# A change to a kernel

A Trainium2 kernel in raw Bass for eight cores. Each change is traced through the code before it is run; then its result is given, and at the end why.

## The inputs

From the reference program:

~~~python
kernel_name = 'mk_seq_preln_d1_jaxref_2048_6dfbfe'
def setup_inputs(seed: int = 0):
    np.random.seed(seed)
    _w = jnp.asarray
    def _L0_attn_setup():
        import jax, jax.numpy as jnp
        import numpy as np
        IN_FEATURES = 2048
        HEAD_NUM = 64
        D = IN_FEATURES // HEAD_NUM
        SCALE = float(np.sqrt(D))
        key = jax.random.key(seed)
        ks = jax.random.split(key, 9)
        F = IN_FEATURES
        x = jax.random.normal(ks[0], (4, 1024, F), dtype=jnp.float32)
        w = lambda k: jax.random.normal(k, (F, F), dtype=jnp.float32) * 0.02
        b = lambda k: jax.random.normal(k, (F,), dtype=jnp.float32) * 0.01
        return {'x': x, 'Wq': w(ks[1]), 'bq': b(ks[2]), 'Wk': w(ks[3]), 'bk': b(ks[4]), 'Wv': w(ks[5]), 'bv': b(ks[6]), 'Wo': w(ks[7]), 'bo': b(ks[8])}
    _L0_attn_in = _L0_attn_setup()
    def _L0_ffn_setup():
        import jax, jax.numpy as jnp
        import numpy as np
        DIM = 2048
        HID = 5632
        ZERO_POINT = 128.0
        def _qlinear(x, wq, scale):
            W = (wq.astype(jnp.float32) - ZERO_POINT) * scale[:, None]
            return jnp.einsum('bsd,hd->bsh', x, W)
        key = jax.random.key(seed)
        ks = jax.random.split(key, 7)
        B, S = (4, 2048)
        sg = jax.random.uniform(ks[1], (HID,)) * (0.02 / np.sqrt(DIM)) + 0.0001
        su = jax.random.uniform(ks[3], (HID,)) * (0.02 / np.sqrt(DIM)) + 0.0001
        sd = jax.random.uniform(ks[5], (DIM,)) * (0.02 / np.sqrt(HID)) + 0.0001
        return {'x': jax.random.normal(ks[0], (B, S, DIM), dtype=jnp.float32), 'wq_gate': jax.random.randint(ks[2], (HID, DIM), 0, 256, dtype=jnp.int32), 's_gate': sg, 'wq_up': jax.random.randint(ks[4], (HID, DIM), 0, 256, dtype=jnp.int32), 's_up': su, 'wq_down': jax.random.randint(ks[6], (DIM, HID), 0, 256, dtype=jnp.int32), 's_down': sd}
    _L0_ffn_in = _L0_ffn_setup()
    _d = {
        "L0_attn_x": _L0_attn_in["x"],
        "L0_attn_Wq": _L0_attn_in["Wq"],
        "L0_attn_bq": _L0_attn_in["bq"],
        "L0_attn_Wk": _L0_attn_in["Wk"],
        "L0_attn_bk": _L0_attn_in["bk"],
        "L0_attn_Wv": _L0_attn_in["Wv"],
        "L0_attn_bv": _L0_attn_in["bv"],
        "L0_attn_Wo": _L0_attn_in["Wo"],
        "L0_attn_bo": _L0_attn_in["bo"],
        "L0_ffn_wq_gate": _L0_ffn_in["wq_gate"],
        "L0_ffn_s_gate": _L0_ffn_in["s_gate"],
        "L0_ffn_wq_up": _L0_ffn_in["wq_up"],
        "L0_ffn_s_up": _L0_ffn_in["s_up"],
        "L0_ffn_wq_down": _L0_ffn_in["wq_down"],
        "L0_ffn_s_down": _L0_ffn_in["s_down"],
    }
    _x0 = _d["L0_attn_x"]
    _d["L0_attn_x"] = jax.random.normal(jax.random.fold_in(jax.random.key(seed), 1), (2, 4096, 2048), dtype=_x0.dtype)
    del _x0
    return _d
~~~

## The kernel

This version passes the check below. Parts that the changes do not touch are left out, as marked.

~~~python
import math
import numpy as np
import concourse.bass as bass
import concourse.mybir as mybir
from concourse.bass_utils import run_bass_kernel_spmd
F32 = mybir.dt.float32
BF16 = mybir.dt.bfloat16
I32 = mybir.dt.int32
AF = mybir.ActivationFunctionType
ALU = mybir.AluOpType
AX = mybir.AxisListType
D = 2048
HID = 5632
NH = 32
NP = 16
TB = 4096
TO = 1024
INVS = 1.0 / math.sqrt(32.0)
EPS = 1e-5
NHC = 44
GRP = 8
NB = 32 * NP
# ... lines 23 to 37 left out
VORD = [[i for part in ORDER0 for (w, i, _) in part if w == "v"]] + \
       [[i for (w, i, _) in ORDER1 if w == "v"]] * (NP - 1)
# ... lines 40 to 45 left out
for _p in range(NP):
# ... lines 47 to 54 left out
EV0 = [0]
for (_, _w, _) in GR:
    EV0.append(EV0[-1] + EVAC[_w])
NG = len(GR)
# ... lines 59 to 61 left out
def target(b):
# ... lines 63 to 65 left out
    if w == NP - 1:
        return (NP - 1) * PER - LATE + min(LATE, 10 * (x + 1))
    return w * PER - LATE + (PER * (x + 1) + 31) // 32
def ends(order, done_by, slots):
    out = [[] for _ in range(slots)]
    done = x = 0
    for (p, w, i, sides) in order:
        for k in range(SIZE[w]):
            for (s, j) in sides:
                if s == k:
                    done += 1
                    while done_by(x) < done:
                        x += 1
                    out[x].append((p,) + side(j))
            done += 1
            while done_by(x) < done:
# ... lines 82 to 84 left out
def quota0(tt):
    if tt < 4:
        return 0
    g = tt // 4 - 1
    return sum(matmuls(o) for o in ORDER0[:g]) + (matmuls(ORDER0[g]) * (tt % 4 + 1) + 3) // 4
ENDS = ends([(p, w, i, s) for p in range(1, NP) for (w, i, s) in ORDER1], target, NB)
ENDS0 = ends([(0, w, i, s) for o in ORDER0[:7] for (w, i, s) in o], quota0, 32)
assert all(b % 32 <= 30 for b in range(NB) for g in ENDS[b] if g[1] == "t")
LASTG = [GIX[(p, w, i)] for p in range(NP) for (w, i) in (("q", 1), ("k", 7), ("v", 7))]
GROUPS = [list(range(g0, min(g0 + GRP, NHC))) for g0 in range(0, NHC, GRP)]
def build():
    nc = bass.Bass("TRN2", target_bir_lowering=False)
    xb = nc.dram_tensor("xb", [TB, D], F32, kind="ExternalInput")
    wq = nc.dram_tensor("wq", [16, 128, D], F32, kind="ExternalInput")
    wk = nc.dram_tensor("wk", [16, 128, D], F32, kind="ExternalInput")
    wv = nc.dram_tensor("wv", [16, 128, D], F32, kind="ExternalInput")
    wo = nc.dram_tensor("wo", [4, 128, 16 * 512], F32, kind="ExternalInput")
    bq = nc.dram_tensor("bq", [D], F32, kind="ExternalInput")
    bk = nc.dram_tensor("bk", [D], F32, kind="ExternalInput")
    bv = nc.dram_tensor("bv", [D], F32, kind="ExternalInput")
    bo = nc.dram_tensor("bo", [D], F32, kind="ExternalInput")
    wg = nc.dram_tensor("wg", [NHC, D, 128], I32, kind="ExternalInput")
    wu = nc.dram_tensor("wu", [NHC, D, 128], I32, kind="ExternalInput")
    wd = nc.dram_tensor("wd", [NHC, 128, D], I32, kind="ExternalInput")
    sg = nc.dram_tensor("sg", [HID], F32, kind="ExternalInput")
    su = nc.dram_tensor("su", [HID], F32, kind="ExternalInput")
    sd = nc.dram_tensor("sd", [D], F32, kind="ExternalInput")
# ... lines 112 to 117 stand in the diff
        a = off[0] if at is None else at
        t = nc.alloc_sbuf_tensor_at(name, shape, dtype, offset=a)
        if at is None:
            per = mybir.dt.size(dtype)
            for s in shape[1:]:
                per *= s
            off[0] = a + ((per + 31) // 32) * 32
        return t
    identb = alloc("identb", [128, 128], BF16)
    identf = alloc("identf", [128, 128], F32)
    swapf = alloc("swapf", [128, 128], F32)
    onesd = alloc("onesd", [128, 128], BF16)
    biasB = [alloc("biasB0", [128, 2], F32), alloc("biasB1", [128, 2], F32)]
    bqs = alloc("bqs", [128, 16], F32)
    bks = alloc("bks", [128, 16], F32)
    bvs = alloc("bvs", [128, 16], F32)
    kqm = alloc("kqm", [128, 12], F32)
    kmx = alloc("kmx", [128, 2], F32)
    qmx = alloc("qmx", [128, 2], F32)
    nprod = alloc("nprod", [128, 2], F32)
    nbig = alloc("nbig", [128, 2], F32)
    nlog = alloc("nlog", [128, 2], F32)
    nroot = alloc("nroot", [128, 2], F32)
    stat = [alloc("stat0", [128, 24], F32), alloc("stat1", [128, 24], F32)]
# ... lines 142 to 147 stand in the diff
    epst = alloc("epst", [128, 1], F32)
    n128 = alloc("n128", [128, 1], F32)
    neg1 = alloc("neg1", [128, 1], F32)
    P_END = off[0]
    R1 = ((P_END + 63) // 64) * 64
    R2 = R1 + 32768
    R3 = R2 + 32768
    FL = R3 + 65536
    lnxT = alloc("lnxT", [128, 16 * TB], BF16, at=R1)
    off[0] = FL
    kk, vv, qq, pt, wb = [None] * 2, [None] * 2, [None] * 2, [None] * 2, [None] * 2
    VC = 64 + 32 * 192
    kk[0] = alloc("kk0", [128, TB], BF16)
    vv[0] = alloc("vv0", [128, VC], BF16)
    wb[0] = alloc("wb0", [128, D], BF16)
# ... lines 163 to 165 left out
    qq[0] = [alloc("qq00", [128, TO], BF16), alloc("qq01", [128, TO], BF16)]
    LA = off[0]
    kk[1] = alloc("kk1", [128, TB], BF16)
    pt[0] = alloc("pt0", [128, 2 * TO], BF16)
    pt[1] = alloc("pt1", [128, 2 * TO], BF16)
    vv[1] = alloc("vv1", [128, VC], BF16)
    qq[1] = [alloc("qq10", [128, TO], BF16), alloc("qq11", [128, TO], BF16)]
    LB = off[0]
    avs = alloc("avs", [128, TO], F32)
    rcp = alloc("rcp", [128, 512], F32)
    fst = alloc("fst", [128, TO], BF16)
    assert off[0] <= 229344, off[0]
    xst = [alloc("xst%d" % i, [128, D], F32, at=LA + 8192 * i) for i in range(3)]
    lnst = [alloc("lnst%d" % i, [128, D], BF16, at=LA + 24576 + 4096 * i) for i in range(2)]
    assert LA + 32768 <= LB
# ... lines 181 to 213 stand in the diff
    kq4 = kqm[:, 8:12].rearrange("p (h g) -> p h g", g=2)
    def weight(p, w):
        n = 3 * p + "qkv".index(w)
        return (wb[0], wb[1], wv0)[n] if n < 3 else wb[(n - 3) % 2]
    def wload(p, w):
        n = 3 * p + "qkv".index(w)
        return d_w[n % 3], 16 * (n // 3 + 1)
    from contextlib import ExitStack
    ctx = ExitStack()
    def sem(name):
        return ctx.enter_context(nc.semaphore(name))
    g_set, g_ident, d_rows, p_rows, a_cols = (sem(n) for n in ("g_set", "g_ident", "d_rows", "p_rows", "a_cols"))
    d_x = [sem("d_x0"), sem("d_x1"), sem("d_x2")]
    v_st, v_ag, a_lnv, a_rs, v_nm, a_ln = (sem(n) for n in ("v_st", "v_ag", "a_lnv", "a_rs", "v_nm", "a_ln"))
    p_lt, v_lt, a_lt = sem("p_lt"), sem("v_lt"), sem("a_lt")
    d_w = [sem("d_w0"), sem("d_w1"), sem("d_w2")]
    p_mm, v_ev, g_sq, g_one = sem("p_mm"), sem("v_ev"), sem("g_sq"), sem("g_one")
    d_v = [sem("d_v0"), sem("d_v1")]
# ... lines 232 to 243 stand in the diff
        def turn_values(p, g):
            n, s = GIX[(p, "v", g)], VORD[p].index(g) % 2
            e.wait_ge(v_ev, EV0[n + 1])
            if g == VORD[p][0]:
                e.wait_ge(g_one, min(p, 1) + 1)
            e.dma_start_transpose(out=vch[p % 2][:, 4 * g:4 * g + 4, 0:128],
                                  in_=vts[s][:, :]).then_inc(d_v[s], 16)
        turned = 0
        for g in range(32):
            if g >= 3:
                e.wait_ge(a_ln, g - 2)
            e.dma_start(out=xst[g % 3][:, :], in_=xb[g * 128:(g + 1) * 128, :]).then_inc(d_x[g % 3], 16)
            if g >= 11 and g % 4 == 3:
                turn_values(0, turned)
                turned += 1
        for g in range(turned, 8):
            turn_values(0, g)
        for w in range(NP):
            if w >= 1:
                for g in VORD[w][4:]:
                    turn_values(w, g)
                e.wait_ge(v_fn, 8 * w)
                e.dma_start(out=featd[w - 1], in_=fst[:, :]).then_inc(d_f, 16)
            if w + 1 < NP:
                for g in VORD[w + 1][:4]:
# ... lines 269 to 283 stand in the diff
                        in_=wg[hc].rearrange("(c p) x -> p c x", p=128)).then_inc(d_g[hc % 2], 16)
# ... lines 285 to 296 stand in the diff
    def gpsimd(e):
        def load_weight(p, w):
            n = 3 * p + "qkv".index(w)
            if n >= 3:
                e.wait_ge(p_mm, LASTG[n - 2 if n >= 5 else n - 3] + 1)
            e.dma_start(out=weight(p, w)[:, :], in_=WT[w][p]).then_inc(wload(p, w)[0], 16)
        def square(p, x):
            i = NORM0[x]
            if i < 8:
                e.wait_ge(v_ev, EV0[GIX[(p, "k", i % 4 + 4)] + 1])
                src_ = kk[p % 2][:, (i // 4) * 2048 + (i % 4) * 512:(i // 4) * 2048 + (i % 4 + 1) * 512]
            else:
                e.wait_ge(v_ev, EV0[GIX[(p, "q", i % 2)] + 1])
                src_ = qq[p % 2][(i - 8) // 2][:, (i % 2) * 512:(i % 2 + 1) * 512]
            if x >= 2:
                e.wait_ge(p_mm, GIX[(p, "n", NORM0[x - 2])] + 1)
            elif p >= 1:
                e.wait_ge(p_mm, GIX[(p - 1, "n", NORM0[x + 10])] + 1)
            e.tensor_tensor(out=sq[x % 2][:, :], in0=src_, in1=src_, op=ALU.mult).then_inc(g_sq, 1)
        for t_, val in ((identb[:, :], 0.0), (identf[:, :], 0.0), (swapf[:, :], 0.0),
                        (epst[:, :], EPS), (n128[:, :], -128.0), (neg1[:, :], -1.0),
# ... lines 318 to 320 left out
        for dst, src in ((ldst[0:16, 0:128], bq), (ldst[32:48, 0:128], bk), (ldst[64:80, 0:128], bv),
                         (lds2[0:44, 0:128], sg), (lds2[64:108, 0:128], su)):
            e.dma_start(out=dst, in_=src.ap().rearrange("(a c) -> a c", c=128)).then_inc(d_rows, 16)
        e.affine_select(out=identb[:, :], in_=identb[:, :], compare_op=ALU.not_equal, fill=1.0,
# ... lines 325 to 337 left out
            e.wait_ge(g_set, 10 + r // 32)
        e.memset(vv[0][:, :], 1.0).then_inc(g_one, 1)
        load_weight(1, "q")
        for x in range(12):
            square(0, x)
        load_weight(1, "k")
        e.wait_ge(p_lt, 64)
        e.memset(vv[1][:, :], 1.0).then_inc(g_one, 1)
        for p in range(1, NP):
            load_weight(p, "v")
            for x in range(10):
                square(p, x)
            if p + 1 < NP:
                load_weight(p + 1, "q")
            for x in range(10, 12):
# ... lines 353 to 388 stand in the diff
        def empty(p, w, i):
            n = GIX[(p, w, i)]
            ps = bkf(BANK[n])
            e.wait_ge(p_mm, n + 1)
            if w == "q":
                for h in range(2):
                    for r in (0, 64):
                        e.tensor_scalar(out=qq[p % 2][h][r:r + 64, i * 512:(i + 1) * 512],
                                        in0=ps[h * 64:(h + 1) * 64, :],
                                        scalar1=bqs[h * 64:(h + 1) * 64, p:p + 1], scalar2=INVS,
                                        op0=ALU.add, op1=ALU.mult).then_inc(v_ev, 1)
            elif w == "k":
                for h in range(2):
                    e.tensor_scalar(out=half(p, h, i), in0=ps[h * 64:(h + 1) * 64, :],
                                    scalar1=bks[h * 64:(h + 1) * 64, p:p + 1], scalar2=None,
                                    op0=ALU.add).then_inc(v_ev, 1)
            elif w == "v":
                s, k = VORD[p].index(i) % 2, 4 * p + VORD[p].index(i) // 2
                if k >= 1:
                    e.wait_ge(d_v[s], 16 * k)
                e.tensor_scalar(out=vts[s][:, :], in0=ps, scalar1=bvs[:, p:p + 1], scalar2=None,
                                op0=ALU.add).then_inc(v_ev, 1)
            elif w == "n":
                if i == NORM0[0] and p >= 1:
                    e.wait_ge(v_mx, 2 * p)
                e.reduce_max(out=kqm[:, i:i + 1], in_=ps, axis=AX.X).then_inc(v_ev, 1)
                if i == NORM0[11]:
                    e.wait_ge(v_ev, EV0[n + 1])
# ... lines 417 to 421 left out
                    if p >= 1:
                        e.wait_ge(v_ev, EV0[GIX[(p - 1, "t", 0)] + 1])
                    e.tensor_tensor(out=nprod[:, :], in0=kmx[:, :], in1=qmx[:, :],
                                    op=ALU.mult).then_inc(v_pr, 1)
            else:
# ... lines 427 to 429 left out
                e.tensor_tensor(out=nbig[:, :], in0=ps[:, 0:2], in1=nprod[:, :],
                                op=ALU.max).then_inc(v_ev, 1)
        for s in range(34):
            if s < 32:
# ... lines 434 to 436 left out
                for i in range(4):
                    e.bn_stats(out=stat[s % 2][:, 6 * i:6 * i + 6],
# ... lines 439 to 443 left out
                e.bn_aggr(out=mv[s % 2][:, :], in_=stat[s % 2][:, :]).then_inc(v_ag, 1)
            if 1 <= s <= 32:
# ... lines 446 to 450 left out
                e.scalar_tensor_tensor(out=negmr[g % 2][:, :], in0=mv[g % 2][:, 0:1], scalar=-1.0,
                                       in1=rstd[g % 2][:, :], op0=ALU.mult,
                                       op1=ALU.mult).then_inc(v_nm, 1)
            if s >= 2:
                g = s - 2
                e.wait_ge(p_lt, 2 * g + 1)
                e.tensor_copy(out=lnx4[:, 0:8, g * 128:(g + 1) * 128],
                              in_=bkb(2 * (g % 2)).rearrange("p (c t) -> p c t", t=128)).then_inc(v_lt, 1)
# ... lines 459 to 465 left out
        def copy_out(d):
            e.wait_ge(p_av, 16 * (d + 1))
            if d >= 1:
                e.wait_ge(v_fn, 4 * d)
            e.tensor_copy(out=avs[:, :], in_=bkf(4, 2)).then_inc(v_av, 1)
        def divide(d, k):
# ... lines 472 to 475 left out
            e.wait_ge(v_av, d + 1)
            if x >= 2:
                e.wait_ge(v_fn, x - 1)
            e.reciprocal(out=r, in_=avs[n0:n0 + 64, c:c + 256]).then_inc(v_rc, 1)
            e.wait_ge(v_rc, x + 1)
            if p == NP - 1:
                dst = featsT[f0:f0 + 64, p * TO + c:p * TO + c + 256]
            else:
                dst = fst[f0:f0 + 64, c:c + 256]
                if p >= 1:
                    e.wait_ge(d_f, 16 * p)
            e.tensor_tensor(out=dst, in0=avs[f0:f0 + 64, c:c + 256], in1=r,
                            op=ALU.mult).then_inc(v_fn, 1)
        for b in range(NB):
            w, x = b // 32, b % 32
            if b >= 16 and b % 16 == 0:
                copy_out(b // 16 - 1)
            for (p, kind, i) in ENDS[b]:
# ... lines 494 to 536 stand in the diff
                e.wait_ge(p_u, hc + 1)
                e.wait_ge(a_si, hc + 1)
                e.scalar_tensor_tensor(out=gub[:, jj * 1024:(jj + 1) * 1024], in0=bkf(2, 2),
                                       scalar=suc[:, hc:hc + 1], in1=gsil[:, :], op0=ALU.mult,
                                       op1=ALU.mult).then_inc(v_gu, 1)
            for it in range(16):
                qt, fh = it // 2, it % 2
                r = res[:, qt * D + fh * 1024:qt * D + (fh + 1) * 1024]
                e.wait_ge(p_d, gi * 16 + it + 1)
                if gi >= 1:
                    e.wait_ge(v_d, (gi - 1) * 16 + it + 1)
# ... lines 548 to 564 stand in the diff
                e.wait_ge(a_nr, p)
            e.activation(out=nlog[:, :], in_=nbig[:, :], func=AF.Ln, bias=0.0,
                         scale=1.0).then_inc(a_nl, 1)
            e.wait_ge(a_nl, p + 1)
            if p >= 1:
                e.wait_ge(a_bb, p)
            e.activation(out=nroot[:, :], in_=nlog[:, :], func=AF.Exp, bias=0.0,
                         scale=0.5).then_inc(a_nr, 1)
            e.wait_ge(a_nr, p + 1)
            if p >= 2:
                e.wait_ge(a_ex, 64 * (p - 1))
            e.activation(out=biasB[p % 2][:, :], in_=nroot[:, :], func=AF.Identity, bias=neg1[:, :],
                         scale=-1.0).then_inc(a_bb, 1)
        e.wait_ge(p_rows, 2)
        e.activation(out=bqs[:, :], in_=bkf(0)[:, 0:16], func=AF.Copy, bias=0.0,
                     scale=INVS).then_inc(a_cols, 1)
        for dst, src in ((bks, bkf(0)[:, 32:48]), (bvs, bkf(0)[:, 64:80]), (sgc, bkf(2)[:, 0:NHC]),
                         (suc, bkf(2)[:, 64:64 + NHC])):
            e.copy(out=dst[:, :], in_=src).then_inc(a_cols, 1)
        e.wait_ge(a_cols, 5)
        e.wait_ge(g_set, 8)
        for s in range(34):
            if s < 32:
# ... lines 588 to 590 left out
                e.activation(out=lnv[s % 2][:, :], in_=mv[s % 2][:, 1:2], func=AF.Ln, bias=epst[:, :],
                             scale=1.0).then_inc(a_lnv, 1)
# ... lines 593 to 596 left out
                e.activation(out=rstd[s % 2][:, :], in_=lnv[s % 2][:, :], func=AF.Exp, bias=0.0,
                             scale=-0.5).then_inc(a_rs, 1)
            if 1 <= s <= 32:
# ... lines 600 to 604 left out
                e.activation(out=lnst[g % 2][:, :], in_=xst[g % 3][:, :], func=AF.Identity,
                             bias=negmr[g % 2][:, :], scale=rstd[g % 2][:, :]).then_inc(a_ln, 1)
            if s >= 2:
                g = s - 2
                e.wait_ge(p_lt, 2 * g + 2)
                e.copy(out=lnx4[:, 8:16, g * 128:(g + 1) * 128],
                       in_=bkb(2 * (g % 2) + 1).rearrange("p (c t) -> p c t", t=128)).then_inc(a_lt, 1)
        bias(0)
        for b in range(NB):
            w, x = b // 32, b % 32
            if x == 0:
                e.wait_ge(a_bb, w + 1)
            for qh in range(2):
                i = 2 * b + qh
                e.wait_ge(p_qk, i + 1)
                if b >= 2:
                    e.wait_ge(p_av, b - 1)
                e.activation(out=pt[b % 2][:, qh * TO:(qh + 1) * TO], in_=bkf(2 * qh, 2), func=AF.Exp,
# ... lines 623 to 648 stand in the diff
            e.activation(out=gsil[:, :], in_=bkf(0, 2), func=AF.Silu, bias=0.0,
                         scale=sgc[:, hc:hc + 1]).then_inc(a_si, 1)
    def tensor(e):
        e.wait_ge(g_ident, 2)
        e.wait_ge(d_rows, 80)
        e.transpose(bkf(0)[:, 0:128], ldst[:, :], identf[:, :]).then_inc(p_rows, 1)
        e.transpose(bkf(2)[:, 0:128], lds2[:, :], identf[:, :]).then_inc(p_rows, 1)
        def group(p, w, i):
            n = GIX[(p, w, i)]
            if PREV[n] is not None:
                e.wait_ge(v_ev, EV0[PREV[n] + 1])
            return bkf(BANK[n])
        def norm(p, i):
            x = NORM0.index(i)
# ... lines 663 to 666 left out
            e.matmul(ps, onesd[:, :], sq[x % 2][:, :], start=True, stop=True).then_inc(p_mm, 1)
        def swap(p):
# ... lines 669 to 672 left out
            e.matmul(ps[:, 0:2], swapf[:, :], nprod[:, :], start=True, stop=True).then_inc(p_mm, 1)
        def produce(p, order):
            for (w, i, sides) in order:
                if w == "t":
                    swap(p)
                    yield
                    continue
# ... lines 680 to 686 left out
                for fi in range(16):
                    for (step, s) in sides:
                        if step == fi and s == "t":
                            swap(p)
                            yield
                        elif step == fi:
                            norm(p, s)
                            yield
                    m = e.matmul(ps, wt[:, fi * 128:(fi + 1) * 128],
                                 lnxT[:, fi * TB + i * 512:fi * TB + (i + 1) * 512],
                                 start=(fi == 0), stop=(fi == 15))
                    if fi == 15:
                        m.then_inc(p_mm, 1)
                    yield
        def produce_all():
            for p in range(1, NP):
# ... lines 703 to 707 left out
        for tt in range(32):
            e.wait_ge(a_ln, tt + 1)
            if tt == 0:
                e.wait_ge(a_cols, 5)
            if tt >= 2:
                e.wait_ge(v_lt, tt - 1)
                e.wait_ge(a_lt, tt - 1)
            for hf in range(2):
                for j in range(8):
                    fi = 8 * hf + j
                    t = e.transpose(bkb(2 * (tt % 2) + hf)[:, j * 128:(j + 1) * 128],
                                    lnst[tt % 2][:, fi * 128:(fi + 1) * 128], identb[:, :])
                t.then_inc(p_lt, 1)
            if tt >= 4:
                g, k = tt // 4 - 1, tt % 4
                if k == 0:
                    part = produce(0, ORDER0[g])
                go(part, quota0(tt) - quota0(tt - 1))
        go(produce(0, ORDER0[7]), matmuls(ORDER0[7]))
        def scores(b):
# ... lines 728 to 732 left out
            if x == 0:
                e.wait_ge(v_ev, EV0[GIX[(w, "k", 7)] + 1])
                e.wait_ge(v_ev, EV0[GIX[(w, "q", 1)] + 1])
            for qh in range(2):
                if b >= 1:
                    e.wait_ge(a_ex, 2 * (b - 1) + qh + 1)
                for th in range(2):
                    r = 64 * th
                    c = h * 2048 + j * 128
                    t = e.matmul(bkf(2 * qh + th), kk[w % 2][r:r + 64, c:c + 128],
# ... lines 743 to 745 left out
        def weighted(b):
            w, x = b // 32, b % 32
            h, j = x // 16, x % 16
            e.wait_ge(a_ex, 2 * b + 2)
            if h == 0 and j % 4 == 0:
                for g in (j // 4, 4 + j // 4):
                    k = VORD[w].index(g)
                    e.wait_ge(d_v[k % 2], 16 * (4 * w + k // 2 + 1))
            if j == 0 and b >= 16:
                e.wait_ge(v_av, b // 16)
            for th in range(2):
                c = 192 * (j + 16 * th) + 128 * h
                for qh in range(2):
                    t = e.matmul(bkf(4 + qh), vv[w % 2][:, c:c + 128],
                                 pt[b % 2][:, qh * TO + th * 512:qh * TO + (th + 1) * 512],
                                 start=(j == 0 and th == 0), stop=(j == 15 and th == 1))
            t.then_inc(p_av, 1)
        part = produce_all()
        for b in range(NB):
            scores(b)
            if b >= 1:
# ... lines 767 to 828 stand in the diff
                        t = e.matmul(bkf(pb + nh),
                                     gub[:, jj * 1024 + qt * 128:jj * 1024 + (qt + 1) * 128],
                                     wdb[:, c0:c0 + 512], start=(jj == 0), stop=(jj == len(grp) - 1))
                t.then_inc(p_d, 1)
    with nc.Block() as blk:
        blk.sync(sync)
        blk.gpsimd(gpsimd)
        blk.vector(vector)
        blk.scalar(scalar)
        blk.tensor(tensor)
    ctx.close()
    return nc
def prep_inputs(L0_attn_x, L0_attn_Wq, L0_attn_bq, L0_attn_Wk, L0_attn_bk,
                L0_attn_Wv, L0_attn_bv, L0_attn_Wo, L0_attn_bo,
# ... lines 843 to 849 left out
    shared = {
        "wq": slab16(L0_attn_Wq), "wk": slab16(L0_attn_Wk), "wv": slab16(L0_attn_Wv),
        "wo": c(wo_.transpose(2, 1, 0, 3).reshape(4, 128, 16 * 512)),
# ... lines 853 to 856 left out
        "wg": c(np.asarray(L0_ffn_wq_gate, np.int32).T.reshape(D, NHC, 128).transpose(1, 0, 2)),
        "wu": c(np.asarray(L0_ffn_wq_up, np.int32).T.reshape(D, NHC, 128).transpose(1, 0, 2)),
        "wd": c(np.asarray(L0_ffn_wq_down, np.int32).T.reshape(NHC, 128, D)),
# ... lines 860 to 864 left out
    for core in range(8):
        b, q = core // 4, core % 4
        m = dict(shared)
        m["xb"] = c(np.roll(x[b], -TO * q, axis=0))
        in_maps.append(m)
    return in_maps
def kernel(**inputs):
    in_maps = prep_inputs(**inputs)
    nc = build()
    res = run_bass_kernel_spmd(nc, in_maps, core_ids=list(range(8)))
    outs = [np.asarray(res.results[i]["out"], dtype=np.float32) for i in range(8)]
    return np.concatenate(outs, axis=0).reshape(2, TB, D)
~~~

## The check

Each version is built for the chip and then run in the instruction-level simulator with its race detector on. The run must end, and the outputs must be finite and agree with the reference within bounds. A version can fail by a data race, a semaphore race, a deadlock, NaN or inf, wrong values, a read of memory that it has not written, or a refusal by the build. The simulator fills memory that was never written with NaN and refuses most reads of bytes that still belong to an earlier tile.

## Change 1, to the kernel above

~~~diff
--- before.py
+++ after.py
@@ -112,6 +112,7 @@
     out = nc.dram_tensor("out", [TO, D], F32, kind="ExternalOutput")
     WT = {"q": wq, "k": wk, "v": wv}
     featd = nc.dram_tensor("featd", [NP, 128, TO], BF16)
+    wob = nc.dram_tensor("wob", [4, 128, 16 * 512], BF16)
     PB = 16512
     off = [PB]
     def alloc(name, shape, dtype, at=None):
@@ -142,6 +143,7 @@
     mv = [alloc("mv0", [128, 2], F32), alloc("mv1", [128, 2], F32)]
     rstd = [alloc("rstd0", [128, 1], F32), alloc("rstd1", [128, 1], F32)]
     negmr = [alloc("negmr0", [128, 1], F32), alloc("negmr1", [128, 1], F32)]
+    nmean = [alloc("nmean0", [128, 1], F32), alloc("nmean1", [128, 1], F32)]
     lnv = [alloc("lnv0", [128, 1], F32), alloc("lnv1", [128, 1], F32)]
     sgc = alloc("sgc", [128, NHC], F32)
     suc = alloc("suc", [128, NHC], F32)
@@ -181,33 +183,37 @@
     wv0 = alloc("wv0", [128, D], BF16, at=LB)
     ldst = alloc("ldst", [128, 128], F32, at=LB + 4096)
     lds2 = alloc("lds2", [128, 128], F32, at=LB + 4096 + 512)
+    G1 = FL
     featsT = alloc("featsT", [128, 16 * TO], BF16, at=R2)
     res = alloc("res", [128, 8 * D], F32, at=R3)
     owbf = [alloc("owbf0", [128, 16 * 512], BF16, at=R1),
             alloc("owbf1", [128, 16 * 512], BF16, at=R1 + 16384),
-            alloc("owbf2", [128, 16 * 512], BF16, at=FL),
-            alloc("owbf3", [128, 16 * 512], BF16, at=FL + 40960)]
-    bob = alloc("bob", [128, D], F32, at=FL + 16384)
-    assert FL + 24576 <= LA
-    ln2xT = alloc("ln2xT", [128, 16 * TO], BF16, at=R1)
-    gub = alloc("gub", [128, GRP * TO], BF16, at=R2)
-    ln2st = alloc("ln2st", [128, 4 * D], BF16, at=R2 + 16384)
-    wdbA = alloc("wdbA", [128, 4 * D], BF16, at=R2 + 16384)
-    wgi = [alloc("wgi0", [128, D], I32, at=FL),
-           alloc("wgi1", [128, D], I32, at=FL + 8192)]
-    wui = [alloc("wui0", [128, D], I32, at=FL + 16384),
-           alloc("wui1", [128, D], I32, at=FL + 24576)]
-    wdi = alloc("wdi", [128, D], I32, at=FL + 32768)
-    wgb = alloc("wgb", [128, D], BF16, at=FL + 40960)
-    wub = alloc("wub", [128, D], BF16, at=FL + 45056)
-    wdbB = alloc("wdbB", [128, 4 * D], BF16, at=FL + 49152)
-    sdb = alloc("sdb", [128, D], F32, at=FL + 65536)
-    gsil = alloc("gsil", [128, TO], BF16, at=FL + 73728)
+            alloc("owbf2", [128, 16 * 512], BF16, at=G1),
+            alloc("owbf3", [128, 16 * 512], BF16, at=G1 + 16384)]
+    ln2xT = alloc("ln2xT", [128, 16 * TO], BF16, at=R2)
+    ln2st = [alloc("ln2st0", [128, D], BF16, at=LA + 24576),
+             alloc("ln2st1", [128, D], BF16, at=LA + 28672)]
+    bob = alloc("bob", [128, D], F32, at=LB)
+    gub = alloc("gub", [128, GRP * TO], BF16, at=R1)
+    wdbA = alloc("wdbA", [128, 4 * D], BF16, at=R1 + 16384)
+    wdbB = alloc("wdbB", [128, 4 * D], BF16, at=G1)
+    sdb = alloc("sdb", [128, D], F32, at=G1 + 16384)
+    wdi = alloc("wdi", [128, D], I32, at=G1 + 24576)
+    gsil = alloc("gsil", [128, TO], BF16, at=G1 + 32768)
+    wgi = [alloc("wgi0", [128, D], I32, at=LA),
+           alloc("wgi1", [128, D], I32, at=LA + 24576)]
+    wui = [alloc("wui0", [128, D], I32, at=LA + 8192),
+           alloc("wui1", [128, D], I32, at=LB)]
+    wgb = alloc("wgb", [128, D], BF16, at=LA + 16384)
+    wub = alloc("wub", [128, D], BF16, at=LA + 20480)
+    assert G1 + 34816 <= LA and LA + 32768 <= LB and LB + 8192 <= 229344
     PSA = nc.alloc_psum_tensor("PSA", [128, 4096], F32)
     def bkf(b, n=1):
         return PSA[:, b * 512:(b + n) * 512]
     def bkb(b, n=1):
         return PSA[:, b * 512:(b + n) * 512].bitcast(BF16)
+    ln2x3 = ln2xT.ap().rearrange("p (c t) -> p c t", t=TO)
+    fts3 = featsT.ap().rearrange("p (a t) -> p a t", t=TO)
     lnx4 = lnxT.ap().rearrange("p (c t) -> p c t", t=TB)
     vch = [t[:, 64:VC].rearrange("p (c x) -> p c x", x=192) for t in vv]
     kq8 = kqm[:, 0:8].rearrange("p (h g) -> p h g", g=4)
@@ -232,12 +238,14 @@
     v_mx, v_pr, a_nl, a_nr, a_bb = (sem(n) for n in ("v_mx", "v_pr", "a_nl", "a_nr", "a_bb"))
     p_qk, a_ex, p_av, v_av, v_rc, v_fn, d_f, d_ft = (
         sem(n) for n in ("p_qk", "a_ex", "p_av", "v_av", "v_rc", "v_fn", "d_f", "d_ft"))
-    d_res, d_bo, v_bo, p_o, v_o = (sem(n) for n in ("d_res", "d_bo", "v_bo", "p_o", "v_o"))
+    d_wc, d_bo, v_bo, p_o, v_o = (sem(n) for n in ("d_wc", "d_bo", "v_bo", "p_o", "v_o"))
+    d_res = [sem("d_res%d" % i) for i in range(8)]
     d_wo = [sem("d_wo%d" % i) for i in range(4)]
-    w_st, w_ag, b_lnv, b_rs, w_nm, b_ln, p_l2, v_l2 = (
-        sem(n) for n in ("w_st", "w_ag", "b_lnv", "b_rs", "w_nm", "b_ln", "p_l2", "v_l2"))
-    d_sd = sem("d_sd")
+    w_st, w_ag, w_nm, b_lnv, b_rs, b_sh, b_ln, p_l2, v_l2, b_l2 = (
+        sem(n) for n in ("w_st", "w_ag", "w_nm", "b_lnv", "b_rs", "b_sh", "b_ln", "p_l2", "v_l2", "b_l2"))
+    d_sd, d_dn = sem("d_sd"), sem("d_dn")
     d_g = [sem("d_g0"), sem("d_g1")]
+    d_u = [sem("d_u0"), sem("d_u1")]
     a_gw, a_uw, v_dw, p_g, p_u, a_si, v_gu, p_d, v_d, d_out = (
         sem(n) for n in ("a_gw", "a_uw", "v_dw", "p_g", "p_u", "a_si", "v_gu", "p_d", "v_d", "d_out"))
     def sync(e):
@@ -269,15 +277,24 @@
                     turn_values(w + 1, g)
         e.wait_ge(p_mm, NG)
         e.wait_ge(v_ev, EV0[NG])
+        e.wait_ge(p_av, 32 * (NP - 1))
+        for s in range(2):
+            e.wait_ge(d_v[s], 16 * 4 * NP)
+        e.wait_ge(d_f, 16 * (NP - 1))
+        e.dma_start(out=fts3[:, 0:NP - 1, :],
+                    in_=featd.ap().rearrange("a p t -> p a t")[:, 0:NP - 1, :]).then_inc(d_ft, 16)
+        e.wait_ge(d_wc, 64)
+        for f in range(4):
+            e.dma_start(out=owbf[f][:, :], in_=wob[f]).then_inc(d_wo[f], 16)
         for i in range(8):
             e.dma_start(out=res[:, i * D:(i + 1) * D],
-                        in_=xb[i * 128:(i + 1) * 128, :]).then_inc(d_res, 16)
-        e.wait_ge(d_f, 16 * (NP - 1))
-        for p in range(NP - 1):
-            e.dma_start(out=featsT[:, p * TO:(p + 1) * TO], in_=featd[p]).then_inc(d_ft, 16)
-        e.wait_ge(p_o, 32)
-        e.wait_ge(v_bo, 8)
+                        in_=xb[i * 128:(i + 1) * 128, :]).then_inc(d_res[i], 16)
+        e.wait_ge(p_av, NB)
+        e.wait_ge(a_ex, 2 * NB)
         for hc in range(NHC):
+            if hc == 1:
+                e.wait_ge(p_l2, 16)
+                e.wait_ge(v_bo, 8)
             if hc >= 2:
                 e.wait_ge(a_gw, hc - 1)
             e.dma_start(out=wgi[hc % 2].ap().rearrange("p (c x) -> p c x", x=128),
@@ -285,12 +302,14 @@
             if hc >= 2:
                 e.wait_ge(a_uw, hc - 1)
             e.dma_start(out=wui[hc % 2].ap().rearrange("p (c x) -> p c x", x=128),
-                        in_=wu[hc].rearrange("(c p) x -> p c x", p=128)).then_inc(d_g[hc % 2], 16)
+                        in_=wu[hc].rearrange("(c p) x -> p c x", p=128)).then_inc(d_u[hc % 2], 16)
+            if hc == 0:
+                e.wait_ge(p_o, 32)
             if hc >= 1:
                 e.wait_ge(v_dw, hc)
-            e.dma_start(out=wdi[:, :], in_=wd[hc][:, :]).then_inc(d_g[hc % 2], 16)
-        e.wait_ge(v_d, 16 * len(GROUPS))
+            e.dma_start(out=wdi[:, :], in_=wd[hc][:, :]).then_inc(d_dn, 16)
         for i in range(8):
+            e.wait_ge(v_d, 16 * (len(GROUPS) - 1) + 2 * i + 2)
             e.dma_start(out=out[i * 128:(i + 1) * 128, :],
                         in_=res[:, i * D:(i + 1) * D]).then_inc(d_out, 16)
         e.wait_ge(d_out, 128)
@@ -353,36 +372,16 @@
                 square(p, x)
             if p + 1 < NP:
                 load_weight(p + 1, "k")
-        e.wait_ge(p_mm, NG)
-        e.wait_ge(v_ev, EV0[NG])
-        e.wait_ge(p_av, 32 * (NP - 1))
+            if p <= 4:
+                e.dma_start(out=wob[p - 1].rearrange("p (a b) -> p a b", b=D),
+                            in_=wo[p - 1].rearrange("p (a b) -> p a b", b=D)).then_inc(d_wc, 16)
+        e.wait_ge(v_fn, 4 * NH)
         e.dma_start(out=bob[:, :],
                     in_=bo.ap().unsqueeze(0).partition_broadcast(128)).then_inc(d_bo, 16)
-        def load_wo(f):
-            e.dma_start(out=owbf[f].ap().rearrange("p (a b) -> p a b", b=D),
-                        in_=wo[f].rearrange("p (a b) -> p a b", b=D)).then_inc(d_wo[f], 16)
-        for f in range(3):
-            load_wo(f)
-        e.wait_ge(p_av, NB)
-        load_wo(3)
-        e.wait_ge(v_bo, 8)
-        e.wait_ge(v_o, 32)
+        e.wait_ge(p_o, 32)
         e.dma_start(out=sdb[:, :],
                     in_=sd.ap().unsqueeze(0).partition_broadcast(128)).then_inc(d_sd, 16)
     def vector(e):
-        def ln_stats(src, st, ag, nm, g):
-            if g >= 1:
-                e.wait_ge(nm, g)
-            for i in range(4):
-                e.bn_stats(out=stat[0][:, 6 * i:6 * i + 6],
-                           in_=src[:, 512 * i:512 * (i + 1)]).then_inc(st, 1)
-            e.wait_ge(st, 4 * (g + 1))
-            e.bn_aggr(out=mv[0][:, :], in_=stat[0][:, :]).then_inc(ag, 1)
-        def ln_shift(rs, ag, nm, g):
-            e.wait_ge(rs, g + 1)
-            e.wait_ge(ag, g + 1)
-            e.scalar_tensor_tensor(out=negmr[0][:, :], in0=mv[0][:, 0:1], scalar=-1.0,
-                                   in1=rstd[0][:, :], op0=ALU.mult, op1=ALU.mult).then_inc(nm, 1)
         def half(p, h, g):
             r, c = (g // 4) * 64, h * 2048 + (g % 4) * 512
             return kk[p % 2][r:r + 64, c:c + 512]
@@ -494,43 +493,55 @@
                 empty(p, kind, i)
             if b >= 16 and 1 <= b % 16 <= 4:
                 divide(b // 16 - 1, b % 16 - 1)
-            if w == NP - 1 and 22 <= x < 30:
-                i = x - 22
-                if i == 0:
-                    e.wait_ge(d_res, 128)
-                    e.wait_ge(d_bo, 16)
-                e.tensor_add(res[:, i * D:(i + 1) * D], res[:, i * D:(i + 1) * D],
-                             bob[:, :]).then_inc(v_bo, 1)
         copy_out(NH - 1)
         for k in range(4):
             divide(NH - 1, k)
-        for fob in range(4):
-            for qt in range(8):
-                i = fob * 8 + qt
+        def add_bias(qt):
+            e.wait_ge(d_res[qt], 16)
+            e.tensor_add(res[:, qt * D:(qt + 1) * D], res[:, qt * D:(qt + 1) * D],
+                         bob[:, :]).then_inc(v_bo, 1)
+        def keep2(qt):
+            e.wait_ge(p_l2, 2 * qt + 1)
+            e.tensor_copy(out=ln2x3[:, 0:8, qt * 128:(qt + 1) * 128],
+                          in_=bkb(6).rearrange("p (c t) -> p c t", t=128)).then_inc(v_l2, 1)
+        e.wait_ge(d_bo, 16)
+        add_bias(0)
+        for qt in range(8):
+            s = qt % 2
+            e.wait_ge(v_bo, qt + 1)
+            for fob in range(4):
                 r = res[:, qt * D + fob * 512:qt * D + (fob + 1) * 512]
-                e.wait_ge(p_o, i + 1)
-                e.wait_ge(v_bo, 8)
-                e.scalar_tensor_tensor(out=r, in0=bkf(qt % 2), scalar=0.0, in1=r, op0=ALU.add,
+                e.wait_ge(p_o, 4 * qt + fob + 1)
+                e.scalar_tensor_tensor(out=r, in0=bkf(fob), scalar=0.0, in1=r, op0=ALU.add,
                                        op1=ALU.add).then_inc(v_o, 1)
-        e.wait_ge(v_o, 32)
-        for tt in range(8):
-            b4 = tt // 4
-            ln_stats(res[:, tt * D:(tt + 1) * D], w_st, w_ag, w_nm, tt)
-            ln_shift(b_rs, w_ag, w_nm, tt)
-            if tt % 4 == 3:
-                for fi in range(16):
-                    e.wait_ge(p_l2, b4 * 16 + fi + 1)
-                    e.tensor_copy(out=ln2xT[:, fi * 1024 + b4 * 512:fi * 1024 + (b4 + 1) * 512],
-                                  in_=bkb(4 + fi % 2)[:, 0:512]).then_inc(v_l2, 1)
+                if qt >= 2 and fob == 0:
+                    e.wait_ge(w_ag, qt - 1)
+                e.wait_ge(v_o, 4 * qt + fob + 1)
+                e.bn_stats(out=stat[s][:, 6 * fob:6 * fob + 6], in_=r).then_inc(w_st, 1)
+            e.wait_ge(w_st, 4 * (qt + 1))
+            if qt >= 2:
+                e.wait_ge(b_lnv, qt - 1)
+                e.wait_ge(w_nm, qt - 1)
+            e.bn_aggr(out=mv[s][:, :], in_=stat[s][:, :]).then_inc(w_ag, 1)
+            e.wait_ge(w_ag, qt + 1)
+            if qt >= 2:
+                e.wait_ge(b_sh, qt - 1)
+            e.tensor_scalar(out=nmean[s][:, :], in0=mv[s][:, 0:1], scalar1=-1.0, scalar2=None,
+                            op0=ALU.mult).then_inc(w_nm, 1)
+            if qt + 1 < 8:
+                add_bias(qt + 1)
+            if qt >= 1:
+                keep2(qt - 1)
+        keep2(7)
         e.wait_ge(d_sd, 16)
         for gi, grp in enumerate(GROUPS):
             for jj, hc in enumerate(grp):
                 wslot = (jj % 4) * D
-                e.wait_ge(d_g[hc % 2], 48 * (hc // 2 + 1))
+                e.wait_ge(d_dn, 16 * (hc + 1))
                 if gi >= 1:
                     e.wait_ge(p_d, 16 * gi)
                 else:
-                    e.wait_ge(p_l2, 32)
+                    e.wait_ge(p_o, 32)
                 e.scalar_tensor_tensor(out=(wdbA if jj < 4 else wdbB)[:, wslot:wslot + D],
                                        in0=wdi[:, :], scalar=-128.0, in1=sdb[:, :], op0=ALU.add,
                                        op1=ALU.mult).then_inc(v_dw, 1)
@@ -548,17 +559,6 @@
                 e.scalar_tensor_tensor(out=r, in0=bkf(4 if it % 2 == 0 else 6, 2), scalar=0.0,
                                        in1=r, op0=ALU.add, op1=ALU.add).then_inc(v_d, 1)
     def scalar(e):
-        def ln_dev(ag, lnv_s, rs, done, g):
-            e.wait_ge(ag, g + 1)
-            if g >= 1:
-                e.wait_ge(rs, g)
-            e.activation(out=lnv[0][:, :], in_=mv[0][:, 1:2], func=AF.Ln, bias=epst[:, :],
-                         scale=1.0).then_inc(lnv_s, 1)
-            e.wait_ge(lnv_s, g + 1)
-            if g >= 1:
-                e.wait_ge(done, g)
-            e.activation(out=rstd[0][:, :], in_=lnv[0][:, :], func=AF.Exp, bias=0.0,
-                         scale=-0.5).then_inc(rs, 1)
         def bias(p):
             e.wait_ge(v_ev, EV0[GIX[(p, "t", 0)] + 1])
             if p >= 1:
@@ -623,26 +623,53 @@
                              bias=biasB[w % 2][:, x // 16:x // 16 + 1], scale=1.0).then_inc(a_ex, 1)
             if x == 31 and w + 1 < NP:
                 bias(w + 1)
-        for tt in range(8):
-            ln_dev(w_ag, b_lnv, b_rs, b_ln, tt)
-            e.wait_ge(w_nm, tt + 1)
-            e.wait_ge(b_rs, tt + 1)
-            if tt >= 4:
-                e.wait_ge(p_l2, 16)
-            e.activation(out=ln2st[:, (tt % 4) * D:(tt % 4 + 1) * D],
-                         in_=res[:, tt * D:(tt + 1) * D], func=AF.Identity, bias=negmr[0][:, :],
-                         scale=rstd[0][:, :]).then_inc(b_ln, 1)
-        e.wait_ge(p_o, 32)
-        for hc in range(NHC):
-            e.wait_ge(d_g[hc % 2], 48 * (hc // 2 + 1))
+        def gate_weight(hc):
+            e.wait_ge(d_g[hc % 2], 16 * (hc // 2 + 1))
             if hc >= 1:
                 e.wait_ge(p_g, hc)
             e.activation(out=wgb[:, :], in_=wgi[hc % 2][:, :], func=AF.Identity, bias=n128[:, :],
                          scale=1.0).then_inc(a_gw, 1)
+        def up_weight(hc):
+            e.wait_ge(d_u[hc % 2], 16 * (hc // 2 + 1))
             if hc >= 1:
                 e.wait_ge(p_u, hc)
             e.activation(out=wub[:, :], in_=wui[hc % 2][:, :], func=AF.Identity, bias=n128[:, :],
                          scale=1.0).then_inc(a_uw, 1)
+        def keep2(qt):
+            e.wait_ge(p_l2, 2 * qt + 2)
+            e.copy(out=ln2x3[:, 8:16, qt * 128:(qt + 1) * 128],
+                   in_=bkb(7).rearrange("p (c t) -> p c t", t=128)).then_inc(b_l2, 1)
+        for qt in range(8):
+            s = qt % 2
+            e.wait_ge(w_ag, qt + 1)
+            if qt >= 2:
+                e.wait_ge(b_rs, qt - 1)
+            e.activation(out=lnv[s][:, :], in_=mv[s][:, 1:2], func=AF.Ln, bias=epst[:, :],
+                         scale=1.0).then_inc(b_lnv, 1)
+            e.wait_ge(b_lnv, qt + 1)
+            if qt >= 2:
+                e.wait_ge(b_ln, qt - 1)
+            e.activation(out=rstd[s][:, :], in_=lnv[s][:, :], func=AF.Exp, bias=0.0,
+                         scale=-0.5).then_inc(b_rs, 1)
+            e.wait_ge(b_rs, qt + 1)
+            e.wait_ge(w_nm, qt + 1)
+            e.activation(out=negmr[s][:, :], in_=nmean[s][:, :], func=AF.Identity, bias=0.0,
+                         scale=rstd[s][:, :]).then_inc(b_sh, 1)
+            e.wait_ge(b_sh, qt + 1)
+            if qt >= 2:
+                e.wait_ge(p_l2, 2 * (qt - 1))
+            e.activation(out=ln2st[s][:, :], in_=res[:, qt * D:(qt + 1) * D], func=AF.Identity,
+                         bias=negmr[s][:, :], scale=rstd[s][:, :]).then_inc(b_ln, 1)
+            if qt >= 1:
+                keep2(qt - 1)
+            if qt == 3:
+                gate_weight(0)
+                up_weight(0)
+        keep2(7)
+        for hc in range(NHC):
+            if hc >= 1:
+                gate_weight(hc)
+                up_weight(hc)
             e.wait_ge(p_g, hc + 1)
             if hc >= 1:
                 e.wait_ge(v_gu, hc)
@@ -767,62 +794,84 @@
                 weighted(b - 1)
             go(part, target(b) - (target(b - 1) if b >= 1 else 0))
         weighted(NB - 1)
-        e.wait_ge(d_ft, 16 * (NP - 1))
-        e.wait_ge(v_fn, 4 * NH)
+        def project(qt, fob, fi):
+            return e.matmul(bkf(fob), featsT[:, fi * TO + qt * 128:fi * TO + (qt + 1) * 128],
+                            owbf[fob][:, fi * 512:(fi + 1) * 512], start=(fi == 0), stop=(fi == 15))
+        def turn2(qt):
+            e.wait_ge(b_ln, qt + 1)
+            if qt >= 1:
+                e.wait_ge(v_l2, qt)
+                e.wait_ge(b_l2, qt)
+            for hf in range(2):
+                for j in range(8):
+                    fi = 8 * hf + j
+                    t = e.transpose(bkb(6 + hf)[:, j * 128:(j + 1) * 128],
+                                    ln2st[qt % 2][:, fi * 128:(fi + 1) * 128], identb[:, :])
+                t.then_inc(p_l2, 1)
+        e.wait_ge(d_ft, 16)
+        e.wait_ge(a_ex, 2 * NB)
+        e.wait_ge(v_ev, EV0[NG])
+        for fi in range(15):
+            for fob in range(4):
+                if fi == 0:
+                    e.wait_ge(d_wo[fob], 16)
+                project(0, fob, fi)
+        e.wait_ge(v_fn, 4 * (NH - 1) + 1)
         for fob in range(4):
-            e.wait_ge(d_wo[fob], 16)
-            for qt in range(8):
-                i = fob * 8 + qt
-                if i >= 2:
-                    e.wait_ge(v_o, i - 1)
+            project(0, fob, 15).then_inc(p_o, 1)
+        for qt in range(1, 8):
+            e.wait_ge(v_fn, 4 * (NH - 1) + qt // 2 + 1)
+            for fob in range(4):
+                e.wait_ge(v_o, 4 * (qt - 1) + fob + 1)
                 for fi in range(16):
-                    t = e.matmul(bkf(qt % 2),
-                                 featsT[:, fi * 1024 + qt * 128:fi * 1024 + (qt + 1) * 128],
-                                 owbf[fob][:, fi * 512:(fi + 1) * 512],
-                                 start=(fi == 0), stop=(fi == 15))
+                    t = project(qt, fob, fi)
                 t.then_inc(p_o, 1)
-        e.wait_ge(v_av, NH)
-        for b4 in range(2):
+            turn2(qt - 1)
+        def gate(hc, nh):
             for fi in range(16):
-                i = b4 * 16 + fi
-                if fi == 0:
-                    e.wait_ge(b_ln, 4 * (b4 + 1))
-                if i >= 2:
-                    e.wait_ge(v_l2, i - 1)
-                for j in range(4):
-                    t = e.transpose(bkb(4 + fi % 2)[:, j * 128:(j + 1) * 128],
-                                    ln2st[:, j * D + fi * 128:j * D + (fi + 1) * 128], identb[:, :])
-                t.then_inc(p_l2, 1)
-        e.wait_ge(v_l2, 32)
+                t = e.matmul(bkf(nh), wgb[:, fi * 128:(fi + 1) * 128],
+                             ln2xT[:, fi * TO + nh * 512:fi * TO + (nh + 1) * 512],
+                             start=(fi == 0), stop=(fi == 15))
+            return t
+        def up(hc, nh):
+            for fi in range(16):
+                t = e.matmul(bkf(2 + nh), wub[:, fi * 128:(fi + 1) * 128],
+                             ln2xT[:, fi * TO + nh * 512:fi * TO + (nh + 1) * 512],
+                             start=(fi == 0), stop=(fi == 15))
+            return t
         e.wait_ge(v_o, 32)
+        e.wait_ge(v_l2, 4)
+        e.wait_ge(b_l2, 4)
+        e.wait_ge(a_gw, 1)
+        gate(0, 0)
+        e.wait_ge(a_uw, 1)
+        up(0, 0)
+        turn2(7)
+        e.wait_ge(v_l2, 8)
+        e.wait_ge(b_l2, 8)
+        gate(0, 1).then_inc(p_g, 1)
+        up(0, 1).then_inc(p_u, 1)
         for gi, grp in enumerate(GROUPS):
             for jj, hc in enumerate(grp):
+                if hc == 0:
+                    continue
                 e.wait_ge(a_gw, hc + 1)
-                if hc >= 1:
-                    e.wait_ge(a_si, hc)
-                for fi in range(16):
-                    for nh in range(2):
-                        c0 = fi * 1024 + nh * 512
-                        t = e.matmul(bkf(nh), wgb[:, fi * 128:(fi + 1) * 128], ln2xT[:, c0:c0 + 512],
-                                     start=(fi == 0), stop=(fi == 15))
-                t.then_inc(p_g, 1)
+                e.wait_ge(a_si, hc)
+                gate(hc, 0)
+                gate(hc, 1).then_inc(p_g, 1)
                 e.wait_ge(a_uw, hc + 1)
-                if hc >= 1:
-                    e.wait_ge(v_gu, hc)
-                for fi in range(16):
-                    for nh in range(2):
-                        c0 = fi * 1024 + nh * 512
-                        t = e.matmul(bkf(2 + nh), wub[:, fi * 128:(fi + 1) * 128],
-                                     ln2xT[:, c0:c0 + 512], start=(fi == 0), stop=(fi == 15))
-                t.then_inc(p_u, 1)
-            e.wait_ge(v_gu, grp[-1] + 1)
-            e.wait_ge(v_dw, grp[-1] + 1)
+                e.wait_ge(v_gu, hc)
+                up(hc, 0)
+                up(hc, 1).then_inc(p_u, 1)
             for it in range(16):
                 qt, fh = it // 2, it % 2
                 pb = 4 if it % 2 == 0 else 6
                 if gi * 16 + it >= 2:
                     e.wait_ge(v_d, gi * 16 + it - 1)
                 for jj in range(len(grp)):
+                    if it == 0:
+                        e.wait_ge(v_gu, grp[jj] + 1)
+                        e.wait_ge(v_dw, grp[jj] + 1)
                     wdb = wdbA if jj < 4 else wdbB
                     for nh in range(2):
                         c0 = (jj % 4) * D + fh * 1024 + nh * 512
~~~

### Trace

1. The diff in order.
 - New DRAM `wob`, a bf16 copy of `wo`; new `nmean` (64 B).
 - Overlays move: `owbf2/3` to G1 and G1+16384, `ln2xT` onto `featsT` (R2), `ln2st0/1` to LA+24576 and LA+28672, `bob` to LB, `gub`/`wdbA` to R1, `wdbB`, `sdb`, `wdi`, `gsil` into G1..G1+34816, `wgi`/`wui` into LA and LB.
 - Semaphores: `d_res` becomes eight, `d_wc`, `d_u`, `d_dn`, `b_sh`, `b_l2` are added.
 - Sync: one DMA for `featsT`, `owbf` from `wob`, an early start of hc 0, output tile by tile.
 - GpSimd: four casts into `wob`, `bob` after `v_fn`, `sdb` after `p_o`.
 - Vector, scalar, tensor: projection by row tile in banks 0-3, norm 2 interleaved, transposes in banks 6 and 7, gate/up split by half.

2. Space. The printed P block sums to 3040 B from 16512, so P_END = 19552, R1 = 19584, FL = 150656. LA-FL has 28800 B printed plus hidden lines 163-165. LA to LB is 8192+4096+4096+12416+4096 = 32896, and LB holds 4096+2048+2048 = 8192. If the hidden lines are `wb[1]`, two `sq` and two `vts` (8192 B), LA-FL = 36992, above 34816, and the end is 228736, under 229344. The hidden sizes are not settled, but the asserts appear to hold.

3. `wob`. `if p <= 4` in `range(1, NP)` issues four casting DMAs from GpSimd, which the Trainium skill's DMA page names as the engine for casts. Sync waits `d_wc` 64 = 4*16, the full total. No partial count can meet it.

4. Does `owbf2/3` overwrite live data at FL? Pair 15 uses index 1, so index 0 last serves pair 14. Sync waits `p_mm` NG, `v_ev` EV0[NG], `p_av` 480 and both `d_v` at 1024 (64 transposes each). These cover `lnxT`, weights, `sq`, `vts`, `kk0`, `vv0` and `qq0`. `fts3[:, 0:15, :]` reads `featd` after `d_f` 240. Closed.

5. Does `ln2xT` on top of `featsT` break the projection? Tile qt reads columns fi*1024+qt*128..+127 and `keep2(qt)` writes the same columns. The write follows `turn2(qt)`, then `b_ln`, then `v_o`, then `p_o` 4*qt+4. Later tiles read other columns. For pair 15, `v_fn` 124+qt//2+1 covers 256-column pieces: qt 0 needs 125, qt 7 needs 128. Closed.

6. Projection banks. fi 0..14 run on banks 0-3 with one open group per bank; `a_ex` 1024 frees them. From qt 1, `v_o` 4*(qt-1)+fob+1 frees bank fob. Banks 6 and 7 are freed by `v_ev` EV0[NG], then by `v_l2` qt and `b_l2` qt. VectorE reads bank 6 and ScalarE bank 7, with no shared bank.

7. Norm chain. At qt = 2: `stat[0]` waits `w_ag` 1, `mv[0]` waits `b_lnv` 1 and `w_nm` 1, `nmean[0]` waits `b_sh` 1, `lnv[0]` waits `b_rs` 1, `rstd[0]` waits `b_ln` 1, `ln2st[0]` waits `p_l2` 2. At qt = 7 the same terms give 6, 6, 6, 6, 6, 6 and 12. `negmr` = -mean*rstd on ScalarE, with `b_ln` already seen. Values and reuse agree.

8. Cycle search. PE `turn2(6)` comes after `project(7)`, whose `v_o` 25..28 come from VectorE's iteration 6. ScalarE `gate_weight(0)` at qt 3 needs `d_g[0]` 16, issued before sync waits `p_o` 32. Sync at hc 1 waits `p_l2` 16, which needs `a_gw` 1 and `a_uw` 1, both fed by hc 0. No cycle appears.

9. FFN. `gate(0,0)` reads tokens 0..511 after `v_l2` 4 and `b_l2` 4; the second half waits 8. `wgi1` over `ln2st` is held by `p_l2` 16 and `wui1` over `bob` by `v_bo` 8. `wdi` has one DMA in flight, by `v_dw` hc. `wdbA/B`, `sdb` and `wdi` wait `p_o` 32. `v_gu` and `v_dw` reach grp[jj]+1 before each first down product. For i = 0 and 7, output waits are 82 and 96, the counts after its 1 and 15 of the sixth group.

10. `bob` at LB spans 8192 B: `avs` (0..4095), `rcp` (4096..6143) and `fst` (6144..8191). The only wait before it is `e.wait_ge(v_fn, 4 * NH)`, 128. That closes `avs` and `rcp`, since every divide is done. `fst` is also read by a DMA: at w = 15 sync does `e.wait_ge(v_fn, 8 * w)`, 120, then `e.dma_start(out=featd[w - 1], in_=fst[:, :]).then_inc(d_f, 16)`, which takes `d_f` to 240.

11. Is that read ordered before the `bob` write? `divide` waits `d_f` 16*p only in the branch for p < 15, so at most 224. Pair 15 writes `featsT` and waits on no `d_f` in the printed lines; lines 472-475 are left out and look like index setup. The 240 wait is on sync alone. What follows sync there, `d_ft`, `d_wo`, `d_res` and later `d_g`, `d_u`, `d_dn`, `d_out`, is waited by PE after `weighted(NB - 1)`, by VectorE after `divide(NH - 1, 3)`, by ScalarE after its last `a_ex` or by sync itself, so nothing feeds back into `v_fn` 128. GpSimd's earlier waits, `p_mm` and `v_ev` among them, precede it too. The DMA page says engines and queues do not order DMAs; the completion semaphore does. So `fst`'s last read and `bob`'s write have no ordering edge.

12. How wide is the gap? The read is issued around block 484 and `bob` after block 511, so in time the read ends long before and the data stays right. Only a detector that follows ordering edges, not clock overlap, reports it. The removed GpSimd waits did not include `d_f` either, but the old `bob` at FL+16384 lay clear of `fst`, and the old `gsil` stopped near LB+5888 under the step 2 sizes.

13. Weighing: arithmetic, banks, slots and progress close. The one open access is the `bob` DMA over `fst` at LB+6144, missing an edge on every schedule though far apart in time. The forecast is a data race, with a pass possible if hidden lines or the detector's method cover it.

Verdict before the run: it fails with a data race (chance of passing: 35 in 100).

### Result

The version failed with a data race.

~~~text
RaceCondition: Single-core race (core 0)
WRITE(bob_113) without proper synchronization with prior op READ(fst_95) that updates d_f to 240, but this WRITE only waited on d_f >= 224. Both are SDMA packets (numbered per (queue, engine) ring, over the whole run, in the order their producers registered them): prior is packets on HWDGE queue of SP (qSPDynamicHW) engines 0,1,2,3,4,5,6,7,8,9,10,11,12,13,14,15 (#174 on engine 0); current is packets on SWDGE queue 0 (qPoolDynamic) engines 0,1,2,3,4,5,6,7,8,9,10,11,12,13,14,15 (#57 on engine 0): different DMA queues, and nothing but a waited semaphore orders packets across queues. Remedy: wait  [cut]
Prior Instruction I-491 :  SP DMACopy out=[dt.bfloat16@featd_set+1835008:[[1024, 128], [1, 1024]]] in=[dt.bfloat16@fst_95_set:[[1024, 128], [1, 1024]]] queue=qSPDynamicHW mode=Copy oob_is_err=True cce_op=AluOpType.bypass single_packet=False ant_dge_precooked=True  update:S[d_f]+=16
Current Instruction I-1503 :  PL DMACopy out=[dt.float32@bob_113_set:[[2048, 128], [1, 2048]]] in=[dt.float32@bo_set:[[0, 128], [1, 2048]]] queue=qPoolDynamic mode=Copy oob_is_err=True cce_op=AluOpType.bypass single_packet=False ant_dge_precooked=False  update:S[d_bo]+=16
~~~

## Trying a fix

Step 11 found this fault: the message's prior read is the `featd[w - 1]` DMA from `fst` at w = 15, raising `d_f` to 240, while the `bob` write reaches only 224 through `v_fn`. The message is cut after "Remedy: wait". GpSimd needs `d_f` 240 itself.

~~~diff
--- before.py
+++ after.py
@@ -377,4 +377,5 @@
                             in_=wo[p - 1].rearrange("p (a b) -> p a b", b=D)).then_inc(d_wc, 16)
         e.wait_ge(v_fn, 4 * NH)
+        e.wait_ge(d_f, 16 * (NP - 1))
         e.dma_start(out=bob[:, :],
                     in_=bo.ap().unsqueeze(0).partition_broadcast(128)).then_inc(d_bo, 16)
~~~

`d_f` ends at 15*16 = 240, so the wait takes its final count and orders `bob` after the last read of `fst`. That read needs only `v_fn` 120, so no cycle arises. `wui1` at LB stays covered by sync's own `d_f` wait and by `v_bo` 8. No space or count changes. The remaining risk is a second fault hidden behind this one, in the overlays on left-out allocations or in the values of the new norm; steps 4 to 9 found none. Chance of passing: 85 in 100.

The patched version passed the check.

The run confirms that GpSimd's wait for `d_f` 240 closes the reported gap and that nothing behind it fails the check; the patched version was not run on a chip. It cures the fault and gives up only a start of `bob` before the last `fst` store lands. "That read needs only `v_fn` 120" is not exact: sync first runs `turn_values(w, g)`, which waits `v_ev`; still no cycle.

## Why change 1 failed

The deciding rule, in the DMA page of the Trainium skill, is that a waited completion semaphore, not the queues or engines, orders a DMA after another one on a different queue. A wait on the compute that shares the buffer carries only the DMA counts which that compute waited for, directly or through another engine.

The older kernel was protected by address: `bob` lay at FL+16384, below LA.

On a chip the ordering gap is equally real, but the store is issued around block 484 and `bob` after block 511, so damage is possible in principle and improbable. Not run.

The trace in hindsight. Steps 10 and 11 decided it and hold. Step 2 guessed the hidden buffers as 8192 B, and step 12's 5888 rests on that guess; the build's success settles only that the asserts held. Step 11 also guessed that the left-out lines of `divide` hold no `d_f` wait; the message bears out that none of them reaches 240. Step 12's doubt about the detector is settled: it reports the missing edge despite the distance. Step 12's "the data stays right" was likely but not assured, since no wait enforces that order. The patched version supports the closures in steps 3 to 9 under the simulator only.

To carry over. When a buffer is moved onto bytes that an earlier DMA reads or writes, find the final completion count of that DMA and check that the new writer waits for it, directly or through another engine. A wait on the compute that last used the region may carry only the count before it.
